# A change to a kernel

A Trainium2 kernel in Tile. Each change is traced through the code before it is run; then its result is given, and at the end why.

## The inputs

From the reference program:

~~~python
kernel_name = 'mk_adj_preln_d4_adj_64_060e91'
~~~

The reference program's inputs, by name, type and shape:

~~~text
x: float32 [4096, 64]
adj: float32 [4096, 4096]
L0_gnn_W: float32 [64, 64]
L0_gnn_b: float32 [64]
L0_gnn_scale: float32 []
L0_gnn_Wq: float32 [64, 64]
L0_gnn_bq: float32 [64]
L0_gnn_scale_q: float32 []
L0_gnn_Wk: float32 [64, 64]
L0_gnn_bk: float32 [64]
L0_gnn_scale_k: float32 []
L0_gnn_att_bias: float32 []
L0_gnn_att_scale: float32 []
L1_gnn_weight: float32 [64, 64]
L1_gnn_bias: float32 [64]
L2_gnn_t: float32 [1]
L3_gnn_W: float32 [64, 128]
~~~

## The kernel

This version passes the check below. Parts that the changes do not touch are left out, as marked.

~~~python
from collections import deque
from contextlib import ExitStack
import concourse.bass as bass
import concourse.tile as tile
from concourse import mybir
from concourse.masks import make_identity
from concourse._compat import with_exitstack
F32 = mybir.dt.float32
BF16 = mybir.dt.bfloat16
FP8 = mybir.dt.float8e4
I16 = mybir.dt.int16
AF = mybir.ActivationFunctionType
ALU = mybir.AluOpType
AX = mybir.AxisListType
I32 = mybir.dt.int32
PSUM = bass.MemoryType.PSUM
N = 4096
D = 64
P = 128
NT = N // P
IB = 512
NIB = N // IB
CI = IB // P
CG = 2
NG = NT // CG
EPS = 1e-5
MAX_NEIGH = 100
V_B, V_BQK, V_BIAS, V_SC = 0, D, 3 * D, 4 * D
NV = 4 * D + 5
W_L, W_QK, W_1, W_X = 0, D, 3 * D, 4 * D
NW = 5 * D
@with_exitstack
def kernel_body(
    ctx: ExitStack,
    tc: tile.TileContext,
    x: bass.AP,
    adjt: bass.AP,
    vecs: bass.AP,
    wts: bass.AP,
    wnb: bass.AP,
    out: bass.AP,
):
    nc = tc.nc
    cpool = ctx.enter_context(tc.tile_pool(name="const", bufs=1))
    bias1 = cpool.tile([P, D], F32, name="bias1")
    nc.scalar.dma_start(out=bias1, in_=vecs[:, V_BIAS : V_BIAS + D].to_broadcast([P, D]))
# ... lines 47 to 65 stand in the diff
    nc.gpsimd.memset(tri, 1.0)
    nc.gpsimd.affine_select(
        out=tri,
        in_=tri,
        compare_op=ALU.is_gt,
        fill=0.0,
        base=0,
        pattern=[[-1, P]],
        channel_multiplier=1,
    )
    after = cpool.tile([P, P], BF16, name="after")
    rest = cpool.tile([P, P], BF16, name="rest")
    diag = tmp.tile([P, P], F32, name="diag")
    nc.vector.tensor_scalar(diag, ident, float(MAX_NEIGH * 128), None, ALU.mult)
    nc.vector.scalar_tensor_tensor(after, tri, -128.0, diag, ALU.mult, ALU.add)
    nc.vector.tensor_scalar(rest, after, -1.0, -128.0, ALU.mult, ALU.add)
    tpool.close()
    exp_s = cpool.tile([P, 3], F32, name="exp_s")
    nc.scalar.activation(exp_s, scal[:, 0:3], AF.Exp)
    att_a = cpool.tile([P, 1], F32, name="att_a")
    att_c = cpool.tile([P, 1], F32, name="att_c")
# ... lines 87 to 93 stand in the diff
    def over_rows(v, r):
        return v.unsqueeze(1).to_broadcast([P, r, v.shape[-1]])
    def model(general):
        sfx = "_g" if general else ""
        stack = ExitStack()
        def pool(name, bufs, on=stack, **kw):
            return on.enter_context(tc.tile_pool(name=name + sfx, bufs=bufs, **kw))
# ... lines 101 to 107 stand in the diff
        def get_mask(mp, ib):
            masks[ib] = mp.tile([P, NT, IB], FP8, name=f"mask{ib}{sfx}")
        def load_mask(ib, g):
            nc.gpsimd.dma_start(out=masks[ib][:, g * CG : (g + 1) * CG, :], in_=adjt[ib, g])
# ... lines 112 to 117 stand in the diff
            if not general:
                for g in range(NG):
# ... lines 120 to 127 stand in the diff
        pe = pool("pe_p", 2, pro_stack, space=PSUM)
        pa = pool("pa_p", 2, pro_stack, space=PSUM)
        v_sb = pro.tile([P, V_BIAS], F32, name="v_sb" + sfx)
        nc.scalar.dma_start(out=v_sb, in_=vecs[:, 0:V_BIAS].to_broadcast([P, V_BIAS]))
        def transposed(pool_, rows, t0, name):
            pt = pe.tile([P, IB], F32, tag="pe", name=f"pt_{name}{sfx}")
            for c in range(CI):
                nc.tensor.transpose(pt[:D, c * P : (c + 1) * P], rows[:, t0 + c, 0:D], ident)
            ht = pool_.tile([D, IB], F32, tag="ht", name=f"ht_{name}{sfx}")
            nc.scalar.copy(ht, pt[:D, :])
            return ht
        def layernorm_relu(pool_, xt, r, to):
            st = pool_.tile([P, r], F32, name="ln_st" + sfx)
            nc.vector.tensor_reduce(st, xt, AX.X, ALU.add)
            nc.vector.tensor_scalar(st, st, -1.0 / D, None, ALU.mult)
            xc = pool_.tile([P, r, D], F32, name="ln_xc" + sfx)
            nc.vector.tensor_tensor(xc, xt, bc(st, r), ALU.add)
            sq = pool_.tile([P, r, D], F32, name="ln_sq" + sfx)
            nc.vector.tensor_tensor(sq, xc, xc, ALU.mult)
            va = pool_.tile([P, r], F32, name="ln_va" + sfx)
            nc.vector.tensor_reduce(va, sq, AX.X, ALU.add)
            nc.vector.tensor_scalar(va, va, 1.0 / D, EPS, ALU.mult, ALU.add)
            nc.scalar.activation(va, va, AF.Sqrt)
            nc.vector.reciprocal(va, va)
            nc.vector.scalar_tensor_tensor(to, xc, 0.0, bc(va, r), ALU.max, ALU.mult)
        def lorentz(tag, t0, r, times, to):
            sq = pro.tile([P, r, D], F32, name=f"{tag}_sq{sfx}")
            nc.vector.tensor_tensor(sq, t0, t0, ALU.mult)
            rr = pro.tile([P, r], F32, name=f"{tag}_rr{sfx}")
            nc.vector.tensor_reduce(rr, sq[:, :, 1:D], AX.X, ALU.add)
            nc.vector.tensor_scalar(rr, rr, 1e-8, None, ALU.max)
            nc.vector.reciprocal(rr, rr)
            sg = pro.tile([P, r], F32, name=f"{tag}_sg{sfx}")
# ... lines 161 to 164 left out
            nc.vector.tensor_tensor(t2, tm, tm, ALU.mult)
            nc.vector.scalar_tensor_tensor(rr, t2, -1.0, rr, ALU.add, ALU.mult)
            nc.scalar.activation(rr, rr, AF.Sqrt)
            nc.vector.tensor_tensor(sq, t0, bc(rr, r), ALU.mult)
            to(tm, sq)
        h0 = pro.tile([P, NT, D], F32, name="h0" + sfx)
        layernorm_relu(pro, x_sb, NT, h0)
        t0 = pro.tile([P, NT, D], F32, name="t0" + sfx)
        for g in range(NT // CI):
            ht = transposed(pro2, h0, g * CI, f"h0_{g}")
            ph = pa.tile([P, CI, D], F32, tag="pa", name=f"ph_{g}{sfx}")
            for c in range(CI):
                nc.tensor.matmul(
                    ph[:, c, :], ht[:, c * P : (c + 1) * P], w_sb[:D, W_L : W_L + D],
                    start=True, stop=True,
                )
            nc.vector.tensor_tensor(
                t0[:, g * CI : (g + 1) * CI, :], ph, over_rows(v_sb[:, V_B : V_B + D], CI), ALU.add
            )
        def times_h(sg, tm):
            nc.vector.tensor_scalar(tm, sg, exp_s[:, 0:1], 1.1, ALU.mult, ALU.add)
        def to_h(tm, sc):
            nc.vector.tensor_copy(fb[:, :, 1:D], sc[:, :, 1:D])
            nc.vector.tensor_copy(fb[:, :, 0], tm)
        lorentz("h", t0, NT, times_h, to_h)
        t1 = pro.tile([P, NT, 2, D], F32, name="t1" + sfx)
        for g in range(NT // CI):
            ht = transposed(pro2, fb, g * CI, f"fb_{g}")
            ph = pa.tile([P, CI, 2 * D], F32, tag="pa", name=f"pqk_{g}{sfx}")
            for c in range(CI):
                nc.tensor.matmul(
                    ph[:, c, :], ht[:, c * P : (c + 1) * P], w_sb[:D, W_QK : W_QK + 2 * D],
                    start=True, stop=True,
                )
            nc.vector.tensor_tensor(
                t1[:, g * CI : (g + 1) * CI, :, :].rearrange("p c s d -> p c (s d)"), ph,
                over_rows(v_sb[:, V_BQK : V_BQK + 2 * D], CI), ALU.add,
            )
        kr = pro.tile([P, NT, D], F32, name="kr" + sfx)
        def times_qk(sg, tm):
            sg2 = sg.rearrange("p (t s) -> p t s", s=2)
            tm2 = tm.rearrange("p (t s) -> p t s", s=2)
            for s in range(2):
                nc.vector.tensor_scalar(
                    tm2[:, :, s], sg2[:, :, s], exp_s[:, 1 + s : 2 + s], 1.1, ALU.mult, ALU.add
                )
        def to_qk(tm, sc):
            tm2 = tm.rearrange("p (t s) -> p t s", s=2)
            sc2 = sc.rearrange("p (t s) d -> p t s d", s=2)
            nc.vector.tensor_copy(fa[:, :, 1:D], sc2[:, :, 0, 1:D])
            nc.vector.tensor_scalar(fa[:, :, 0], tm2[:, :, 0], -1.0, None, ALU.mult)
            nc.vector.tensor_copy(kr[:, :, 1:D], sc2[:, :, 1, 1:D])
            nc.vector.tensor_copy(kr[:, :, 0], tm2[:, :, 1])
        lorentz("qk", t1.rearrange("p t s d -> p (t s) d"), 2 * NT, times_qk, to_qk)
        for g in range(NT // 8):
            pt = pe.tile([P, 4, P], F32, tag="pe", name=f"pk_{g}{sfx}")
            for c in range(4):
                nc.tensor.transpose(
                    pt[:, c, :],
                    kr[:, (g * 4 + c) * 2 : (g * 4 + c) * 2 + 2, :].rearrange("p t d -> p (t d)"),
                    ident,
                )
            nc.scalar.copy(kt[:, g * 4 : (g + 1) * 4, :], pt)
        pro_stack.close()
# ... lines 229 to 244 stand in the diff
            for _ in range(3):
                nc.gpsimd.tensor_tensor(a, y, y, ALU.mult)
                nc.gpsimd.tensor_tensor(a, a, v, ALU.mult)
# ... lines 248 to 296 stand in the diff
        def block(ib):
            return slice(ib * CI, (ib + 1) * CI)
        def load(stream, ib, g, name):
            at = stream.tile([P, CG, IB], F32, tag="at", name=f"{name}_{ib}_{g}{sfx}")
# ... lines 301 to 318 stand in the diff
                )
# ... lines 320 to 361 stand in the diff
            for c in range(CG):
                half = slice(c * D, (c + 1) * D)
                nc.tensor.matmul(
# ... lines 365 to 371 stand in the diff
                nc.vector.tensor_tensor(att, ps, at, ALU.mult)
                nc.vector.tensor_scalar(mask, at, 0.0, None, ALU.not_equal, saturate=False)
            else:
                nc.vector.tensor_tensor(att, ps, mask, ALU.mult)
            return att
        def gather(acc, lhs, g, rhs):
            for c in range(CG):
                t = g * CG + c
                nc.tensor.matmul(
                    acc[c * D : (c + 1) * D, :], lhs[:, t, :], rhs[:, c, :],
                    start=(t == c), stop=(t == NT - CG + c), skip_group_check=True,
                )
        AHEAD = EARLY * NG
# ... lines 385 to 390 stand in the diff
                now = []
                for d in range(2):
                    if k + AHEAD + d < len(todo) and not general:
                        load_mask(*todo[k + AHEAD + d])
# ... lines 395 to 460 stand in the diff
                start=(t == NT - 1 and which is after), stop=True, skip_group_check=True,
            )
        def main_parts(s3, t):
            return s3[:, t, 0:2, :].rearrange("p k d -> p (k d)")
        def low_parts(acc, s3, pair):
            for c, (t, rhs) in enumerate(pair):
                nc.tensor.matmul(
                    acc[c * D : (c + 1) * D, :], s3[:, t, 2, :], rhs,
# ... lines 469 to 549 stand in the diff
                    gather(acc, rows32, g, load(stream2, ib, g, f"at{layer}"))
                return
            for t in ts:
                nc.tensor.matmul(
# ... lines 554 to 644 stand in the diff
                    for d in range(CG):
                        nc.tensor.matmul(
                            pd[:, c : c + 1], at[:, d, c * P : (c + 1) * P], one,
# ... lines 648 to 687 stand in the diff
def kernel(
    x, adj, L0_gnn_W, L0_gnn_b, L0_gnn_scale, L0_gnn_Wq, L0_gnn_bq, L0_gnn_scale_q,
    L0_gnn_Wk, L0_gnn_bk, L0_gnn_scale_k, L0_gnn_att_bias, L0_gnn_att_scale,
    L1_gnn_weight, L1_gnn_bias, L2_gnn_t, L3_gnn_W,
):
    import numpy as np
    import concourse.bacc as bacc
    from concourse.bass_utils import run_bass_kernel_spmd
    def arr(a):
        return np.asarray(a)
    vecs = [
        L0_gnn_b, L0_gnn_bq, L0_gnn_bk, L1_gnn_bias,
        L0_gnn_scale, L0_gnn_scale_q, L0_gnn_scale_k, L0_gnn_att_bias, L0_gnn_att_scale,
    ]
    w3 = arr(L3_gnn_W)
    wnb = np.zeros((D + 1, D + 1), w3.dtype)
    wnb[:D, :D] = w3[:, D:].T
    wnb[D, D] = 1
    arrays = {
        "x_dram": arr(x).reshape(NT, P, D).transpose(1, 0, 2),
        "adjt_dram": arr(adj).reshape(NIB, IB, NG, CG, P).transpose(0, 2, 4, 3, 1),
        "vecs_dram": np.concatenate([arr(v).reshape(-1) for v in vecs]).reshape(1, NV),
        "wts_dram": np.concatenate(
            [
                arr(L0_gnn_W).T, arr(L0_gnn_Wq).T, arr(L0_gnn_Wk).T,
                arr(L1_gnn_weight), w3[:, :D].T,
            ],
            axis=1,
        ),
        "wnb_dram": wnb,
    }
    arrays = {k: np.ascontiguousarray(v) for k, v in arrays.items()}
    nc = bacc.Bacc("TRN2", target_bir_lowering=False, num_devices=1)
    args = [
        nc.dram_tensor(k, v.shape, mybir.dt.from_np(v.dtype), kind="ExternalInput").ap()
        for k, v in arrays.items()
    ]
    args.append(nc.dram_tensor("out_dram", (P, NT, D), F32, kind="ExternalOutput").ap())
# ... lines 726 to 730 left out
~~~

## The check

Each version is built for the chip and then run in the instruction-level simulator with its race detector on. The run must end, and the outputs must be finite and agree with the reference within bounds. A version can fail by a data race, a semaphore race, a deadlock, NaN or inf, wrong values, a read of memory that it has not written, or a refusal by the build. The simulator fills memory that was never written with NaN and refuses most reads of bytes that still belong to an earlier tile. Tile gives a tile its slot at its first write; tiles of one tag take their slots in the order in which the code first writes them, while other ready work may be reordered; a deadlock over slots is found when the kernel is built.

## Change 1, to the kernel above

~~~diff
--- before.py
+++ after.py
@@ -47,19 +47,20 @@
     scal = cpool.tile([P, 5], F32, name="scal")
     nc.scalar.dma_start(out=scal, in_=vecs[:, V_SC : V_SC + 5].to_broadcast([P, 5]))
     w_sb = cpool.tile([P, NW], F32, name="w_sb")
-    wnb_sb = cpool.tile([P, D], F32, name="wnb_sb")
+    wxn_sb = cpool.tile([P, 2, D], F32, name="wxn_sb")
     for s in range(2):
         half = slice(s * D, (s + 1) * D)
         nc.scalar.dma_start(out=w_sb[half, :], in_=wts)
-        nc.scalar.dma_start(out=wnb_sb[half, :], in_=wnb[0:D, 0:D])
+        nc.scalar.dma_start(out=wxn_sb[half, 0, :], in_=wts[:, W_X : W_X + D])
+        nc.scalar.dma_start(out=wxn_sb[half, 1, :], in_=wnb[0:D, 0:D])
     one = cpool.tile([P, 1], F32, name="one")
     nc.vector.memset(one, 1.0)
-    unstep = cpool.tile([P, 1], F32, name="unstep")
-    nc.vector.memset(unstep, -1.0 / 128)
     eps = cpool.tile([P, 1], F32, name="eps")
     nc.vector.memset(eps, EPS)
     ident = cpool.tile([P, P], F32, name="ident")
     make_identity(nc, ident)
+    unstep = cpool.tile([P, 3], F32, name="unstep")
+    nc.vector.tensor_scalar(unstep, ident[:, 0 : 2 * 32 + 1 : 32], -1.0 / 128, None, ALU.mult)
     tpool = ExitStack()
     tmp = tpool.enter_context(tc.tile_pool(name="tmp", bufs=1))
     tri = tmp.tile([P, P], F32, name="tri")
@@ -87,7 +88,7 @@
     nc.vector.reciprocal(att_a, scal[:, 4:5])
     nc.vector.tensor_scalar(att_a, att_a, 2.0, None, ALU.mult)
     nc.vector.tensor_tensor(att_c, att_a, scal[:, 3:4], ALU.add)
-    odd = cpool.tile([P, NIB * NG], F32, name="odd")
+    odd = cpool.tile([P, NIB * NT], F32, name="odd")
     UNIT = 2.0 ** (127 - MAX_NEIGH)
     def bc(col, r):
         return col.unsqueeze(2).to_broadcast([P, r, D])
@@ -101,7 +102,7 @@
         main = pool("main", 1)
         x_sb = main.tile([P, NT, D], F32, name="x_sb" + sfx)
         fa = main.tile([P, NT, D], F32, name="fa" + sfx)
-        degs = main.tile([P, NT], F32, name="degs" + sfx)
+        rdegs = main.tile([P, NT], F32, name="rdegs" + sfx)
         nc.sync.dma_start(out=x_sb, in_=x)
         order0 = tuple(reversed(range(NIB)))
         masks = {}
@@ -112,6 +113,8 @@
         EARLY = 3
         parts = pool("parts", 1)
         s3a = parts.tile([P, NT, 3, D], BF16, name="s3a" + sfx)
+        epi = pool("epi", 1)
+        pm = pool("pm", 1, space=PSUM)
         mp0 = pool("mask_a", 1, side="right")
         for ib in order0[:EARLY]:
             get_mask(mp0, ib)
@@ -120,8 +123,8 @@
                     load_mask(ib, g)
         l0 = ExitStack()
         kpool = pool("kpool", 1, l0)
+        fb = kpool.tile([P, NT, D], F32, name="fb" + sfx)
         kt = kpool.tile([P, NT // 2, P], F32, name="kt" + sfx)
-        fb = kpool.tile([P, NT, D], F32, name="fb" + sfx)
         pro_stack = ExitStack()
         pro = pool("pro", 1, pro_stack, side="right")
         pro2 = pool("pro2", 2, pro_stack, side="right")
@@ -229,16 +232,36 @@
         mp1 = pool("mask_b", 1, side="right")
         for ib in order0[EARLY:]:
             get_mask(mp1, ib)
-        def thirds(epi, h, s3, rows, tag):
-            res = epi.tile([P, CI, D], F32, tag="res", name=f"res{tag}{sfx}")
+        def rows_tile(name, tag, on=epi, bufs=1, dtype=F32):
+            return on.tile([P, CI, D], dtype, tag=name, name=f"{name}{tag}{sfx}", bufs=bufs)
+        def small(name, tag):
+            return epi.tile([P, CI], F32, tag=name, name=f"{name}{tag}{sfx}")
+        def evacuated(ib, acc, layer, scale=1.0, vector=False):
+            asb = epi.tile([P, IB], F32, tag="asb", name=f"asb{layer}_{ib}{sfx}", bufs=3)
+            if vector:
+                nc.vector.tensor_scalar(asb, acc, scale, None, ALU.mult)
+            elif scale != 1.0:
+                nc.scalar.activation(asb, acc, AF.Copy, scale=scale)
+            else:
+                nc.scalar.copy(asb, acc)
+            return asb
+        def turned(asb, on, name, tag):
+            pt = on.tile([P, CI, P], F32, tag=name, name=f"pt{tag}{sfx}")
+            for c in range(CI):
+                nc.tensor.transpose(pt[:, c, :], asb[:, c * P : (c + 1) * P], ident)
+            return pt
+        def halves_summed(to, pt):
+            nc.vector.tensor_reduce(
+                to, pt.rearrange("p c (s d) -> p c d s", s=2), AX.X, ALU.add
+            )
+        def thirds(h, s3, rows, tag):
+            res = rows_tile("res", tag)
             nc.gpsimd.tensor_copy(s3[:, rows, 0, :], h)
             nc.gpsimd.tensor_tensor(res, h, s3[:, rows, 0, :], ALU.subtract)
             nc.gpsimd.tensor_copy(s3[:, rows, 1, :], res)
             nc.gpsimd.tensor_tensor(s3[:, rows, 2, :], res, s3[:, rows, 1, :], ALU.subtract)
-        def small(epi, name, tag):
-            return epi.tile([P, CI], F32, tag=name, name=f"{name}{tag}{sfx}")
-        def rsqrt(epi, v, tag):
-            y, a = small(epi, "rs_y", tag), small(epi, "rs_a", tag)
+        def rsqrt(v, tag):
+            y, a = small("rs_y", tag), small("rs_a", tag)
             nc.vector.tensor_scalar(
                 y.bitcast(I32), v.bitcast(I32), -0.5, 1597463007.0, ALU.mult, ALU.add
             )
@@ -248,49 +271,45 @@
                 nc.gpsimd.tensor_scalar(a, a, -0.5, 1.5, ALU.mult, ALU.add)
                 nc.gpsimd.tensor_tensor(y, y, a, ALU.mult)
             return y
-        def norm(epi, rows, st, h, tag, table):
-            nst = small(epi, "nst", tag)
-            nc.vector.tensor_scalar(nst, st, -1.0 / D, None, ALU.mult)
-            junk = epi.tile([P, CI, D], BF16, tag="junk", name=f"junk{tag}{sfx}")
-            va = small(epi, "va", tag)
-            for c in range(CI):
-                nc.scalar.activation(
-                    junk[:, c, :], x_sb[:, rows.start + c, :], AF.Square,
-                    bias=nst[:, c : c + 1], accum_out=va[:, c : c + 1],
-                )
-            yield
+        def norm(rows, h, tag, table):
+            xr = x_sb[:, rows, :]
+            st = small("st", tag)
+            nc.vector.tensor_reduce(st, xr, AX.X, ALU.add)
+            nc.vector.tensor_scalar(st, st, -1.0 / D, None, ALU.mult)
+            yield
+            xc = rows_tile("xc", tag)
+            nc.gpsimd.tensor_tensor(xc, xr, bc(st, CI), ALU.add)
+            yield
+            sq = rows_tile("sq", tag)
+            nc.scalar.activation(sq, xc, AF.Square)
+            yield
+            va = small("va", tag)
+            nc.vector.tensor_reduce(va, sq, AX.X, ALU.add)
             if table:
-                rs = small(epi, "rs", tag)
+                yield
+                rs = small("rs", tag)
                 nc.scalar.activation(rs, va, AF.Sqrt, bias=eps, scale=1.0 / D)
+                yield
                 nc.vector.reciprocal(rs, rs)
             else:
-                nc.gpsimd.tensor_scalar(va, va, 1.0 / D, EPS, ALU.mult, ALU.add)
-                rs = rsqrt(epi, va, "n" + tag)
-            yield
-            nb = small(epi, "nb", tag)
-            nc.vector.tensor_tensor(nb, nst, rs, ALU.mult)
-            yield
-            for c in range(CI):
-                nc.scalar.activation(
-                    h[:, c, :], x_sb[:, rows.start + c, :], AF.Relu,
-                    bias=nb[:, c : c + 1], scale=rs[:, c : c + 1],
-                )
-        def add_rows(epi, rows, y, by, tag):
-            st = small(epi, "st", tag)
-            for c in range(CI):
-                xr = x_sb[:, rows.start + c, :]
-                nc.vector.scalar_tensor_tensor(
-                    xr, y[:, c, :], by(c), xr, ALU.mult, ALU.add, accum_out=st[:, c : c + 1]
-                )
-            return st
+                nc.vector.tensor_scalar(va, va, 1.0 / D, EPS, ALU.mult, ALU.add)
+                rs = rsqrt(va, tag)
+                yield
+                yield
+            nc.vector.scalar_tensor_tensor(h, xc, 0.0, bc(rs, CI), ALU.max, ALU.mult)
+            yield
         jobs = deque()
-        def step(n=1):
-            for _ in range(n):
-                if jobs:
-                    try:
-                        next(jobs[0])
-                    except StopIteration:
-                        jobs.popleft()
+        def push(job, lag):
+            jobs.append([job, lag])
+        def step():
+            for job in list(jobs):
+                if job[0] is not None and next(job[0], jobs) is jobs:
+                    job[0] = None
+                job[1] -= 1
+                if job[1] > 0:
+                    break
+            while jobs and jobs[0][0] is None and jobs[0][1] <= 0:
+                jobs.popleft()
         def drain():
             while jobs:
                 step()
@@ -301,18 +320,17 @@
             nc.sync.dma_start(out=at, in_=adjt[ib, g])
             return at
         work = pool("work0", 1, l0)
-        epi0 = pool("epi0", 1, l0)
-        stream0 = pool("stream0", 2, l0) if general else None
+        stream0 = pool("stream0", 1, l0) if general else None
         pp = pool("pp0", 3, l0, space=PSUM)
         pa0 = pool("pa0", 1, l0, space=PSUM)
-        pe0 = pool("pe0", 1, l0, space=PSUM)
         qts = {}
         def queries(ib):
             qd = work.tile([P, CI, 2, D], F32, tag="qd", name=f"qd_{ib}{sfx}")
             for s in range(2):
                 nc.gpsimd.tensor_copy(qd[:, :, s, :], fa[:, block(ib), :])
-            yield
-            pt = pe0.tile([P, CI, P], F32, tag="pe", name=f"pq_{ib}{sfx}")
+            for _ in range(9):
+                yield
+            pt = pm.tile([P, CI, P], F32, tag="pr", name=f"pq_{ib}{sfx}")
             for c in range(CI):
                 nc.tensor.transpose(
                     pt[:, c, :], qd[:, c, :, :].rearrange("p s d -> p (s d)"), ident
@@ -320,42 +338,34 @@
             qt = work.tile([P, IB], F32, tag="qt", name=f"qt_{ib}{sfx}", bufs=2)
             nc.scalar.copy(qt, pt.rearrange("p c i -> p (c i)"))
             qts[ib] = qt
-        def rows0(ib, acc):
-            tag, epi = f"0_{ib}", epi0
+        def rows0(ib, asb):
+            tag = f"0_{ib}"
             rows = block(ib)
-            asb = epi.tile([P, IB], F32, tag="asb", name=f"asb{tag}{sfx}", bufs=1)
-            nc.scalar.copy(asb, acc)
-            yield
-            pt = pe0.tile([P, CI, P], F32, tag="pe", name=f"pr{tag}{sfx}")
-            for c in range(CI):
-                nc.tensor.transpose(pt[:, c, :], asb[:, c * P : (c + 1) * P], ident)
-            yield
-            low = epi.tile([P, CI, D], F32, tag="prod", name=f"low{tag}{sfx}", bufs=1)
-            nc.scalar.copy(low, pt[:, :, D : 2 * D])
-            sup = epi.tile([P, CI, D], F32, tag="sup", name=f"sup{tag}{sfx}")
-            nc.vector.tensor_tensor(sup, pt[:, :, 0:D], low, ALU.add)
-            yield
-            sq = epi.tile([P, CI, D], F32, tag="junk", name=f"sq{tag}{sfx}")
+            yield
+            yield
+            pt = turned(asb, pm, "pr", tag)
+            yield
+            sup = rows_tile("sup", tag)
+            halves_summed(sup, pt)
+            yield
+            sq = rows_tile("sq", tag)
             nc.scalar.activation(sq, sup, AF.Square)
-            inn = small(epi, "inn", tag)
-            nc.vector.tensor_reduce(inn, sq[:, :, 1:D], AX.X, ALU.add)
-            yield
-            nc.vector.tensor_tensor(inn, inn, sq[:, :, 0], ALU.subtract)
+            yield
+            inn = small("inn", tag)
+            nc.vector.tensor_reduce(inn, sq, AX.X, ALU.add)
+            nc.vector.scalar_tensor_tensor(inn, sq[:, :, 0], -2.0, inn, ALU.mult, ALU.add)
             nc.vector.scalar_tensor_tensor(inn, inn, -1.0, inn, ALU.mult, ALU.max)
             nc.vector.tensor_scalar(inn, inn, 1e-8, None, ALU.max)
-            rs = rsqrt(epi, inn, "i" + tag)
-            yield
-            yield
-            yield
-            st = add_rows(epi, rows, sup, lambda c: rs[:, c : c + 1], tag)
+            rs = rsqrt(inn, tag)
+            nc.gpsimd.tensor_tensor(sup, sup, bc(rs, CI), ALU.mult)
+            nc.gpsimd.tensor_tensor(x_sb[:, rows, :], x_sb[:, rows, :], sup, ALU.add)
+            yield
             yield
             h = fa[:, rows, :]
-            yield from norm(epi, rows, st, h, tag, False)
-            yield
-            thirds(epi, h, s3a, rows, tag)
+            yield from norm(rows, h, tag, False)
+            thirds(h, s3a, rows, tag)
             nc.gpsimd.tensor_tensor(
-                x_sb[:, rows, :], x_sb[:, rows, :],
-                over_rows(bias1, CI), ALU.add,
+                x_sb[:, rows, :], x_sb[:, rows, :], over_rows(bias1, CI), ALU.add
             )
         def scores(ib, g):
             ps = pp.tile([P, CG, IB], F32, tag="pp", name=f"ps_{ib}_{g}{sfx}")
@@ -365,7 +375,9 @@
                     ps[:, c, :], kt[half, g, :], qts[ib][half, :], start=True, stop=True
                 )
             nc.scalar.activation(ps, ps, AF.Sigmoid, bias=att_c, scale=att_a)
-            att = work.tile([P, CG, IB], F32, tag="att", name=f"att_{ib}_{g}{sfx}", bufs=2 if general else 4)
+            att = work.tile(
+                [P, CG, IB], F32, tag="att", name=f"att_{ib}_{g}{sfx}", bufs=2 if general else 3
+            )
             mask = masks[ib][:, g * CG : (g + 1) * CG, :]
             if general:
                 at = load(stream0, ib, g, "at0")
@@ -385,6 +397,7 @@
         with tc.manual_schedule():
             for _ in queries(order0[0]):
                 pass
+            asking = iter(())
             todo = [(ib, g) for ib in order0 for g in range(NG)]
             acc, late = None, []
             for k in range(0, len(todo) + 2, 2):
@@ -395,66 +408,84 @@
                     if k < len(todo):
                         now.append((*todo[k + d], scores(*todo[k + d])))
                     step()
+                    next(asking, None)
                 for ib, g, att in late:
                     if g == 0:
                         acc = pa0.tile([P, IB], F32, tag="pa", name=f"acc0_{ib}{sfx}")
                         if ib > 0:
-                            jobs.append(queries(ib - 1))
+                            asking = queries(ib - 1)
                     gather(acc, fb, g, att)
                     if g == NG - 1:
-                        jobs.append(rows0(ib, acc))
-                        step()
+                        push(rows0(ib, evacuated(ib, acc, 0)), 10)
                 late = now
-            drain()
+            if general:
+                drain()
         l0.close()
+        s3b = ck = None
+        if not general:
+            late_parts = pool("parts_b", 1)
+            s3b = late_parts.tile([P, NT, 3, D], BF16, name="s3b")
+            ck = pool("ck", 1)
         l1 = ExitStack()
-        late_parts = pool("parts_b", 1)
-        s3b = late_parts.tile([P, NT, 3, D], BF16, name="s3b" + sfx)
         work1 = pool("work1", 1, l1)
-        epi1 = pool("epi1", 1, l1)
-        stream1 = None if general else pool("stream1", 2, l1)
         pc = pool("pc", 1, l1, space=PSUM)
         pa1 = pool("pa1", 1, l1, space=PSUM)
-        pe1 = pool("pe1", 1, l1, space=PSUM)
-        def check_tile(k, stream):
-            ib, g = divmod(k, NG)
-            at = load(stream, ib, g, "atc")
-            flat = at.rearrange("p c i -> p (c i)")
+        checks = deque(() if general else range(NIB * NT))
+        def check():
+            if not checks:
+                return
+            k = checks.popleft()
+            ib, t = divmod(k, NT)
+            at = ck.tile([P, IB], F32, tag="ck", name=f"ck_{k}", bufs=4)
+            nc.sync.dma_start(out=at, in_=adjt[ib, t // CG][:, t % CG, :])
             nc.vector.scalar_tensor_tensor(
-                flat, flat, 0.0, flat, ALU.not_equal, ALU.not_equal, accum_out=odd[:, k : k + 1]
-            )
-        checks = deque(() if general else range(NIB * NG))
-        def check(stream):
-            if checks:
-                check_tile(checks.popleft(), stream)
-        def rows1(ib, asb, csb, lane):
-            tag, epi = f"1_{ib}", epi1
+                at, at, 0.0, at, ALU.not_equal, ALU.not_equal, accum_out=odd[:, k : k + 1]
+            )
+        def flagged(flag):
+            bad = small("bad", "")[:, 0:1]
+            nc.vector.tensor_reduce(bad, odd, AX.X, ALU.add)
+            yield
+            yield
+            pf = pm.tile([P, CI], F32, tag="pr", name="pf")
+            nc.tensor.matmul(pf[0:1, 0:1], bad, one, start=True, stop=True)
+            yield
+            nc.vector.tensor_scalar(flag, pf[0:1, 0:1], 1.0, None, ALU.min)
+        def rows1(ib, asb):
+            tag = f"1_{ib}"
             rows = block(ib)
-            pt = pe1.tile([P, CI, D], F32, tag="pr", name=f"pr{tag}{sfx}")
+            xr = x_sb[:, rows, :]
+            yield
+            pt = pm.tile([P, CI, D], F32, tag="pr", name=f"pr{tag}{sfx}")
             for c in range(CI):
                 nc.tensor.matmul(
                     pt[:, c, :], asb[:, c * P : (c + 1) * P], w_sb[:, W_1 : W_1 + D],
                     start=True, stop=True,
                 )
             yield
-            st = add_rows(epi, rows, pt, lambda c: 1.0, tag)
+            nc.vector.tensor_tensor(xr, xr, pt, ALU.add)
             yield
             h = fa[:, rows, :]
-            yield from norm(epi, rows, st, h, tag, True)
-            yield
-            thirds(epi, h, s3b, rows, tag)
-            nc.vector.scalar_tensor_tensor(
-                x_sb[:, rows, :], h, -0.1, x_sb[:, rows, :], ALU.mult, ALU.add
-            )
-            yield
-            if csb is not None:
-                pd = pe1.tile([P, CI], F32, tag="pd", name=f"pd_{ib}")
-                for c in range(CI):
-                    nc.tensor.matmul(
-                        pd[:, c : c + 1], csb[lane : lane + 1, c * P : (c + 1) * P], unstep[lane : lane + 1, :],
-                        start=True, stop=True,
-                    )
-                nc.vector.tensor_scalar(degs[:, rows], pd, 1.0, None, ALU.max)
+            yield from norm(rows, h, tag, True)
+            if not general:
+                thirds(h, s3b, rows, tag)
+            nc.vector.scalar_tensor_tensor(xr, h, -0.1, xr, ALU.mult, ALU.add)
+        csb = None
+        if not general:
+            csb = work1.tile([P, IB], F32, name="csb")
+            nc.gpsimd.memset(csb, 0.0)
+        def degrees_of(blocks):
+            yield
+            n = len(blocks)
+            pd = pm.tile([P, CI, n], F32, tag="pr", name=f"pd_{blocks[0]}")
+            for c in range(CI):
+                nc.tensor.matmul(
+                    pd[:, c, :], csb[:, c * P : (c + 1) * P], unstep[:, 0:n], start=True, stop=True
+                )
+            yield
+            rows = slice(blocks[0] * CI, (blocks[-1] + 1) * CI)
+            to = rdegs[:, rows].rearrange("p (s c) -> p s c", s=n)
+            nc.vector.tensor_scalar(to, pd.rearrange("p c s -> p s c"), 1.0, None, ALU.max)
+            nc.vector.reciprocal(rdegs[:, rows], rdegs[:, rows])
         def count(cnt, ib, t, which):
             nc.tensor.matmul(
                 cnt, which, masks[ib][:, t, :],
@@ -469,81 +500,92 @@
                     start=False, stop=False, skip_group_check=True,
                 )
         BATCH = 4
+        GROUPS = ((0, 1, 2), (3, 4, 5), (6, 7))
+        def relu(w, cnt, cols, vector):
+            if vector:
+                nc.vector.tensor_scalar(w[:, cols], cnt[:, cols], 0.0, None, ALU.max)
+            else:
+                nc.scalar.activation(w[:, cols], cnt[:, cols], AF.Relu)
+        def weights(blocks, cnts, t):
+            ws = []
+            whole, left, right = slice(0, IB), slice(0, IB // 2), slice(IB // 2, IB)
+            for s, (cnt, ib) in enumerate(zip(cnts, blocks)):
+                w = work1.tile([P, IB], I16, tag=f"w{s}", name=f"w_{ib}_{t}{sfx}", bufs=BATCH + 1)
+                if len(blocks) == 3 and s < 2:
+                    relu(w, cnt, whole, s == 1)
+                else:
+                    relu(w, cnt, left, False)
+                    relu(w, cnt, right, True)
+                ws.append(w.bitcast(BF16))
+            return ws
         with tc.manual_schedule():
-            for blocks in ((0, 1, 2), (3, 4, 5), (6, 7)):
+            accs = {}
+            def products(blocks, t, ws):
+                if t == NT - 1:
+                    for s, ib in enumerate(blocks):
+                        accs[ib] = pa1.tile([P, IB], F32, tag=f"pa{s}", name=f"acc1_{ib}{sfx}")
+                for ib, w in zip(blocks, ws):
+                    nc.tensor.matmul(
+                        accs[ib], main_parts(s3a, t), w, start=(t == NT - 1), stop=False,
+                        skip_group_check=True,
+                    )
+                if t == 0:
+                    for s, ib in enumerate(blocks):
+                        push(rows1(ib, evacuated(ib, accs[ib], 1, UNIT, s == 1)), 7)
+                    if general:
+                        drain()
+            late = None
+            for blocks in GROUPS:
                 cnts = [
                     pc.tile([P, IB], F32, tag=f"pc{s}", name=f"cnt_{ib}{sfx}")
                     for s, ib in enumerate(blocks)
                 ]
-                accs, lows, late = None, [], None
-                def products(t, ws):
-                    for acc, w in zip(accs, ws):
-                        nc.tensor.matmul(
-                            acc, main_parts(s3a, t), w, start=(t == NT - 1), stop=False,
-                            skip_group_check=True,
-                        )
-                    lows.append((t, ws))
+                lows = []
                 for t in reversed(range(NT)):
                     for cnt, ib in zip(cnts, blocks):
                         count(cnt, ib, t, after)
-                    ws = []
-                    for s, (cnt, ib) in enumerate(zip(cnts, blocks)):
-                        w = work1.tile(
-                            [P, IB], I16, tag=f"w{s}", name=f"w_{ib}_{t}{sfx}", bufs=BATCH + 2
-                        )
-                        if s == 1:
-                            nc.vector.tensor_scalar(w, cnt, 0.0, None, ALU.max)
-                        else:
-                            nc.scalar.activation(w, cnt, AF.Relu)
-                        ws.append(w.bitcast(BF16))
+                    ws = weights(blocks, cnts, t)
                     if late is not None:
-                        if accs is None:
-                            accs = [
-                                pa1.tile([P, IB], F32, tag=f"pa{s}", name=f"acc1_{ib}{sfx}")
-                                for s, ib in enumerate(blocks)
-                            ]
                         products(*late)
                     for cnt, ib in zip(cnts, blocks):
                         if t > 0 or not general:
                             count(cnt, ib, t, rest)
+                    if t == 0 and not general:
+                        for s, cnt in enumerate(cnts):
+                            lane = slice(32 * s, 32 * s + 1)
+                            if s == 1:
+                                nc.vector.tensor_copy(csb[lane, :], cnt[lane, :])
+                            else:
+                                nc.scalar.copy(csb[lane, :], cnt[lane, :])
+                        push(degrees_of(blocks), 3)
+                    lows.append((t, ws))
                     if len(lows) == BATCH:
-                        for s, acc in enumerate(accs):
+                        for s, ib in enumerate(blocks):
                             for b in range(0, BATCH, 2):
-                                low_parts(acc, s3a, [(u, ws_[s]) for u, ws_ in lows[b : b + 2]])
-                        lows.clear()
-                    late = (t, ws)
-                    if t % 3:
-                        check(stream1)
+                                low_parts(accs[ib], s3a, [(u, ws_[s]) for u, ws_ in lows[b : b + 2]])
+                        lows = []
+                    late = (blocks, t, ws)
+                    if len(blocks) == 3 or t % 2:
+                        check()
                     step()
-                products(*late)
-                for s, acc in enumerate(accs):
-                    for b in range(0, BATCH, 2):
-                        low_parts(acc, s3a, [(u, ws_[s]) for u, ws_ in lows[b : b + 2]])
-                csb = None
-                if not general:
-                    csb = epi1.tile([P, IB], F32, tag="csb", name=f"csb_{blocks[0]}")
-                for s, (ib, acc) in enumerate(zip(blocks, accs)):
-                    if not general:
-                        lane = slice(32 * s, 32 * s + 1)
-                        nc.scalar.copy(csb[lane, :], cnts[s][lane, :])
-                    asb = epi1.tile([P, IB], F32, tag="asb", name=f"asb1_{ib}{sfx}", bufs=3)
-                    if s == 1:
-                        nc.vector.tensor_scalar(asb, acc, UNIT, None, ALU.mult)
-                    else:
-                        nc.scalar.activation(asb, acc, AF.Copy, scale=UNIT)
-                    jobs.append(rows1(ib, asb, csb, 32 * s))
-            if general:
-                drain()
-            if not general:
-                drain()
+            products(*late)
         l1.close()
         l2 = ExitStack()
         epi2 = pool("epi2", 1, l2)
-        f2 = pool("f2", 1, l2)
-        fb = f2.tile([P, NT, D], F32, name="fb2" + sfx)
-        stream2 = pool("stream2", 2, l2)
-        pa2 = pool("pa2", 3, l2, space=PSUM)
-        pe2 = pool("pe2", 1, l2, space=PSUM)
+        stream2 = own_sb = v_sb3 = None
+        if general:
+            stream2 = pool("stream2", 2, l2)
+            own_sb = epi2.tile([P, NT, D], F32, name="own" + sfx)
+            v_sb3 = epi2.tile([P, NT, D], F32, name="v3" + sfx)
+        pa2 = pool("pa2", 4, l2, space=PSUM)
+        pm2 = pool("pm2", 1, l2, space=PSUM)
+        beats = [0]
+        def beat():
+            step()
+            beats[0] += 1
+            check()
+            if beats[0] % 6 == 0:
+                check()
         def products23(acc, ib, ts, s3, rows32, layer):
             if general:
                 for g in range(NG):
@@ -554,91 +596,98 @@
                     acc, main_parts(s3, t), masks[ib][:, t, :],
                     start=(t == 0), stop=False, skip_group_check=True,
                 )
-                if t % 2:
-                    step()
+                if t % 4 == 3:
+                    beat()
             for t in ts[::2]:
                 low_parts(acc, s3, [(u, masks[ib][:, u, :]) for u in (t, t + 1)])
-        def sums(layer, s3, rows32, done):
+                if t % 8 == 6:
+                    beat()
+        def sums(layer, s3, rows32, done, lead, split):
             def start(ib, ts):
                 acc = pa2.tile([P, IB], F32, tag="pa", name=f"acc{layer}_{ib}{sfx}")
                 products23(acc, ib, ts, s3, rows32, layer)
                 return acc
-            first, rest_ = list(range(24)), list(range(24, NT))
-            begun = {} if general else {ib: start(ib, first) for ib in range(2)}
-            if not general:
-                for ib, acc in begun.items():
-                    products23(acc, ib, rest_, s3, rows32, layer)
-                    done(ib, acc)
+            if general:
+                lead = 0
+            begun = [start(ib, list(range(split))) for ib in range(lead)]
             for ib in range(NIB):
-                if ib not in begun:
-                    done(ib, start(ib, list(range(NT))))
-                for _ in range(4):
-                    check(stream2)
-        def rows2(ib, acc):
-            tag, epi = f"2_{ib}", epi2
+                if ib < lead:
+                    acc = begun[ib]
+                    products23(acc, ib, list(range(split, NT)), s3, rows32, layer)
+                else:
+                    acc = start(ib, list(range(NT)))
+                done(ib, acc)
+                if general:
+                    drain()
+        def rows2(ib, asb):
+            tag = f"2_{ib}"
             rows = block(ib)
-            h = fa[:, rows, :]
-            asb = epi.tile([P, IB], F32, tag="asb", name=f"asb{tag}{sfx}", bufs=2)
-            nc.scalar.copy(asb, acc)
-            yield
-            pt = pe2.tile([P, CI, 2, D], F32, tag="pr", name=f"pr{tag}{sfx}")
-            for c in range(CI):
-                nc.tensor.transpose(
-                    pt[:, c, :, :].rearrange("p s d -> p (s d)"), asb[:, c * P : (c + 1) * P], ident
-                )
-            yield
-            prod = epi.tile([P, CI, 2, D], F32, tag="prod", name=f"prod{tag}{sfx}", bufs=2)
-            for s in range(2):
-                nc.vector.tensor_tensor(prod[:, :, s, :], pt[:, :, s, :], h, ALU.mult)
-            outer = small(epi, "inn", tag)
+            xr, h = x_sb[:, rows, :], fa[:, rows, :]
+            yield
+            yield
+            pt = turned(asb, pm2, "pt", tag)
+            yield
+            prod = epi2.tile([P, CI, 2, D], F32, tag="prod", name=f"prod{tag}{sfx}")
+            nc.vector.tensor_tensor(
+                prod, pt.rearrange("p c (s d) -> p c s d", s=2),
+                h.unsqueeze(2).to_broadcast([P, CI, 2, D]), ALU.mult,
+            )
+            yield
+            outer = small("inn", tag)
             nc.vector.tensor_reduce(
                 outer, prod.rearrange("p c s d -> p c (s d)"), AX.X, ALU.add
             )
             nc.vector.tensor_scalar(outer, outer, -0.01, 1.0, ALU.mult, ALU.add)
             yield
-            st = small(epi, "st", tag)
+            nc.gpsimd.tensor_tensor(xr, xr, bc(outer, CI), ALU.add)
+            yield
+            h3 = rows_tile("sup", tag)
+            yield from norm(rows, h3, tag, True)
+            pt = pm2.tile([P, CI, P], F32, tag="ph", name=f"ph{tag}{sfx}")
+            for c in range(CI // 2):
+                nc.tensor.transpose(
+                    pt[:, c, :], h3[:, 2 * c : 2 * c + 2, :].rearrange("p c d -> p (c d)"), ident
+                )
+            yield
+            ht = epi2.tile([P, CI // 2, P], F32, tag="ht", name=f"ht{tag}{sfx}")
+            nc.scalar.copy(ht, pt[:, 0 : CI // 2, :])
+            yield
+            pn = [
+                pm2.tile([P, 2 * CI, D], F32, tag=t, name=f"pn{tag}_{t}{sfx}") for t in ("pt", "ph")
+            ]
             for c in range(CI):
-                xr = x_sb[:, rows.start + c, :]
-                nc.scalar.activation(
-                    xr, xr, AF.Identity, bias=outer[:, c : c + 1], accum_out=st[:, c : c + 1]
-                )
-            yield
-            h3 = fb[:, rows, :]
-            yield from norm(epi, rows, st, h3, tag, True)
-            yield
-            thirds(epi, h3, s3a, rows, tag)
-        def rows3(ib, acc):
-            tag, epi = f"3_{ib}", epi2
+                s, k = c % 2, c // 2
+                half = slice(s * D, (s + 1) * D)
+                nc.tensor.matmul(
+                    pn[s][:, 2 * k : 2 * k + 2, :].rearrange("p s d -> p (s d)"), ht[half, k, :],
+                    wxn_sb[half, :, :].rearrange("p s d -> p (s d)"), start=True, stop=True,
+                )
+            yield
+            own = (own_sb if general else fa)[:, rows, :]
+            v = v_sb3[:, rows, :] if general else rows_tile("v", tag, epi2)
+            for s in range(2):
+                nc.scalar.copy(own[:, s::2, :], pn[s][:, 0 : CI : 2, :])
+                nc.scalar.copy(v[:, s::2, :], pn[s][:, 1 : CI : 2, :])
+            yield
+            if not general:
+                thirds(v, s3a, rows, tag)
+        def rows3(ib, asb):
+            tag = f"3_{ib}"
             rows = block(ib)
-            asb = epi.tile([P, IB], F32, tag="asb", name=f"asb{tag}{sfx}", bufs=2)
-            nc.scalar.copy(asb, acc)
-            pt = pe2.tile([P, IB], F32, tag="pr", name=f"ph{tag}{sfx}")
-            for c in range(CI):
-                nc.tensor.transpose(pt[:D, c * P : (c + 1) * P], fb[:, rows.start + c, :], ident)
-            ht = epi.tile([D, IB], F32, tag="ht", name=f"ht{tag}{sfx}", bufs=2)
-            nc.scalar.copy(ht, pt[:D, :])
-            yield
-            pn = pe2.tile([P, 2, CI, D], F32, tag="pn", name=f"pn{tag}{sfx}")
-            for c in range(CI):
-                cols = slice(c * P, (c + 1) * P)
-                nc.tensor.matmul(
-                    pn[:, 0, c, :], ht[:, cols], w_sb[:D, W_X : W_X + D], start=True, stop=True
-                )
-                nc.tensor.matmul(pn[:, 1, c, :], asb[:, cols], wnb_sb, start=True, stop=True)
-            yield
-            rdeg = small(epi, "inn", tag)
-            nc.vector.reciprocal(rdeg, degs[:, rows])
-            own = epi.tile([P, CI, D], F32, tag="sup", name=f"own{tag}{sfx}")
-            nc.scalar.copy(own, pn[:, 0, :, :])
-            y = epi.tile([P, CI, D], F32, tag="y", name=f"y{tag}{sfx}", bufs=2)
-            for c in range(CI):
-                nc.vector.scalar_tensor_tensor(
-                    y[:, c, :], pn[:, 1, c, :], rdeg[:, c : c + 1], own[:, c, :], ALU.mult, ALU.add
-                )
+            yield
+            yield
+            pt = turned(asb, pm2, "pt", tag)
+            yield
+            y = rows_tile("y", tag, epi2, 2)
+            halves_summed(y, pt)
+            nc.vector.tensor_tensor(y, y, bc(rdegs[:, rows], CI), ALU.mult)
+            yield
+            own = (own_sb if general else fa)[:, rows, :]
+            nc.vector.tensor_tensor(y, y, own, ALU.add)
             nc.vector.scalar_tensor_tensor(y, y, 0.0, x_sb[:, rows, :], ALU.max, ALU.add)
             nc.sync.dma_start(out=out[:, rows, :], in_=y)
         def degrees(ib):
-            pd = pe2.tile([P, CI], F32, tag="pr", name=f"pdg_{ib}")
+            pd = pm2.tile([P, CI], F32, tag="pt", name=f"pdg_{ib}")
             for g in range(NG):
                 at = load(stream2, ib, g, "atd")
                 for c in range(CI):
@@ -648,40 +697,31 @@
                             start=(g == 0 and c == 0 and d == 0), stop=(g == NG - 1 and d == CG - 1),
                             skip_group_check=True,
                         )
-            nc.vector.tensor_scalar(degs[:, block(ib)], pd, 1.0, None, ALU.max)
+            to = rdegs[:, block(ib)]
+            nc.vector.tensor_scalar(to, pd, 1.0, None, ALU.max)
+            nc.vector.reciprocal(to, to)
         flag = None
         with tc.manual_schedule():
             def done2(ib, acc):
-                jobs.append(rows2(ib, acc))
-                step()
-                if general:
-                    drain()
+                push(rows2(ib, evacuated(ib, acc, 2)), 8)
             def done3(ib, acc):
-                jobs.append(rows3(ib, acc))
-                step()
-                if general:
-                    drain()
-            sums(2, s3b, fa, done2)
-            drain()
+                nonlocal flag
+                push(rows3(ib, evacuated(ib, acc, 3)), 1)
+                if ib == NIB - 2 and not general:
+                    while checks:
+                        check()
+                    flag = cpool.tile([1, 1], I32, name="flag")
+                    push(flagged(flag), 1)
+            sums(2, s3b, fa, done2, 3, 24)
             if general:
                 for ib in range(NIB):
                     degrees(ib)
-            sums(3, s3a, fb, done3)
-            if not general:
-                while checks:
-                    check(stream2)
-                bad = epi2.tile([P, 1], F32, tag="bad", name="bad")
-                nc.vector.tensor_reduce(bad, odd, AX.X, ALU.add)
-                pf = pe2.tile([P, CI], F32, tag="pr", name="pf")
-                nc.tensor.matmul(pf[0:1, 0:1], bad, one, start=True, stop=True)
-                flag = cpool.tile([1, 1], I32, name="flag")
-                nc.vector.tensor_scalar(flag, pf[0:1, 0:1], 1.0, None, ALU.min)
+            sums(3, s3a, v_sb3, done3, 3, 28)
             drain()
         l2.close()
         stack.close()
         return flag
-    flag = cpool.tile([1, 1], I32, name="flag")
-    nc.vector.memset(flag, 1)
+    flag = model(False)
     any_odd = nc.values_load(flag[0:1, 0:1], min_val=0, max_val=1)
     with tc.If(any_odd > 0):
         model(True)
~~~

### Trace

1. Hunks in order.
   - Constants: `wxn_sb` [P,2,D], `unstep` [P,3] cut from `ident`, `odd` [P,256].
   - Pools: `rdegs`; `epi` and PSUM `pm` now live for the whole model; `fb`/`kt` swapped.
   - Helpers: `evacuated`, `turned`, `halves_summed`, new `norm`, `push`/`step` with lags.
   - Layer 0: `queries` and `rows0` share tag `pr`; `att` has 3 slots.
   - Layer 1: `ck`, `rows1`, one `csb`, `degrees_of`, split relu, `w` with 5 slots, no fast-path drain.
   - Layers 2 and 3: four `pa2` slots, `pt`/`ph`, leads and splits, `v` in `s3a`, `own` in `fa`.
   - End: `flag = model(False)`, so the fast path runs first.

2. PSUM banks. Prologue: pe 2 + pa 2 + pm 1 = 5. Layer 0: `pp` is 4096 B, so 3×2, plus pa0 1, plus pm 1 = 8. Layer 1: 3+3+1 = 7. Layers 2 and 3: 4+2+1 = 7. All fit.

3. SBUF is close, so bytes are added with 32 B padding.
   - const: 256+32+1280+512+32+32+512+32+256+256+32+32+32+1024+32 = 4352.
   - main 16512, `s3a` 12288.
   - epi: asb 6144, four row tiles 4096, seven smalls 224 = 10464.
   - masks 8×16384 = 131072. Base 174688.
   - Layer 0 adds 16384+18432: 209504.
   - Layer 1 adds 12288 (`s3b`) + 8192 (`ck`) + 2048 (`csb`) + 15360 (`w`): 212576.
   - Layer 2 is 174688+12288+8192+6144 = 201312.
   The Trainium skill's SBUF page gives 224 KiB less 16 KiB, 212992 B. Layer 1 fits by a few hundred bytes, which leaves some doubt.

4. Can `queries` write `pr` (one slot) while `rows0` still has a read to come? `rows0` is pushed at the end of iteration k=16(j+1). Its steps 1 and 2 fall in the next iteration, at whose end `asking` is set. Step 3 transposes and step 4 reduces. `queries` touches `pr` on its 10th `next`, beside job step 12. Twelve `next` calls occur before the scores of the next block, so `qts` is set in time. No slot cycle.

5. `rows1` lags by 7, so the second job starts on step 7 of the first. `pr` is used in steps 2 and 3, `xc` 5 to 9, `sq` 6 and 7, `rs` 8 and 9, `res` 10. The second job's `xc` is first written on step 11 of the first. `degrees_of` with lag 3 uses `pr` in steps 2 and 3, and `rows1` reaches it later. Clean.

6. Layer 1 loop. At t=31 there are counts and `w`; at t=30 `products` of 31 makes `accs` with start. At t=28 `lows` holds four entries and low parts for 28 are added before its main part; the group is already started, so order does not matter. At t=0 the low parts run, then the next iteration or the final `products(*late)` adds main 0 and evacuates. `w` has five slots; at most four earlier tiles of a tag hold pending reads when a new one is written. `rows0(0)`, about 13 steps, writes `s3a` rows 0..3 well before iteration t=2 reads row 3. Closed.

7. Degrees: `ident[:, 0:65:32]` gives columns 0, 32, 64, scaled by -1/128. So column s picks lane 32s of `csb`; other lanes are zeroed by memset or hold finite old counts times 0. The rearranges match blocks of four columns. Right values.

8. Who reads `csb` last? It lives in `work1`, on `l1`. For blocks (6,7) `push(degrees_of(blocks), 3)` is followed by one `step()`, which runs only to the first yield. Then comes `l1.close()`, and the matmul on `csb` is issued at the first beat of layer 2. Is the memory overwritten? `epi2` may reuse it, but its first write is `prod` in `rows2` step 4. The first lead takes 27 beats and the matmul is issued on beat 1. `prod` waits for the transposes in `turned`, later on TensorE than the matmul, and the skill says matmuls complete in program order. The bytes are intact and ordered by that chain. Whether the builder objects to a use after close does not show here; this stays a risk.

9. Layer 2 split: the first three blocks use t<24, and `rows1(6)`, `rows1(7)` finish by about beat 18 of 27, before t≥24 is read. `rows2` has 17 steps at lag 8, so jobs are at least 7 steps apart. `pt` is held in steps 3–4 and 15–16, residues 3,4 and 1,2 mod 7; `ph` in 13–14 and 15–16, residues 6,0 and 1,2. No overlap. `asb` with 3 slots: reads at 3, 10, 17; the fourth evacuation is at 18. Closed.

10. Layer 3: are rows 24..27 of `s3a` written in time? Pushes fall at 0,3,6,18,30,42,54,66. `rows2(6)` runs 55 to 71. `sums(3)` starts at 66 and makes six beats up to t=23, reaching 72, before t=24 is read. Block 7 ends at 83; t=28 is read after 30 beats, at 96. The margin is one beat, and it holds.

11. `rows2` matmuls: `ht[half]` and `wxn_sb[half]` both start at 0 or 64; the two row tiles write to separate tiles `pt` and `ph`, meeting the skill's row-tile rule. Indices 0,2 give own and 1,3 give v, for chunks 2k+s. `own` replaces `fa` only in step 16, after h was read in step 4. In the general path `own_sb` and `v_sb3` are separate. GpSimd touches only SBUF in the new lines.

12. Math: full sum minus 2·sq0 equals the old inner product. Aggregating h3·Wn before dividing by degree is the same linear map. Math aside: `odd` has 256 columns, all filled before `flagged`; `flag` is written by its fourth step, inside the final drain, before `values_load`.

13. Weighing: no certain fault follows from the printed lines. The riskiest access is the `csb` read after `l1.close()`, closed by its issue on the first layer-2 beat, ahead of every `epi2` write; next comes the margin of a few hundred bytes. The forecast is a pass, with doubt on that read.

Verdict before the run: it passes the check (chance of passing: 66 in 100).

### Result

The version passed the check. It also gave the right result on a Trainium2 chip.

## Why change 1 passed

A near version failed with a data race:

~~~text
PsumBankConflict: PSUM bank conflict (core 0): PE WRITE(pn2_0_4858) and the earlier PE WRITE(pn2_0_4858) both use PSUM bank 5, partitions 0-31, and nothing orders them: the earlier instruction is PE instruction #3287 and engine PE is only synchronized with PE instructions through #3262. PSUM collision: two Tensor Engine matmuls from different row tiles (stationary operands at SBUF partitions 0 and 64, tiling mode 64x128) write the same PSUM bank quadrant (partitions 0-127 and 0-127) without ordering. The PE array runs different row tiles of one tiling mode concurrently; on trn2 this is NRT error 1004 (PSUM_COLLISION) at 4 or more fp32 columns per matmul and silently wrong sums at 1-2 columns [cut]
~~~

From that version to this one:

~~~diff
--- before.py
+++ after.py
@@ -644,5 +644,5 @@
             h3 = rows_tile("sup", tag)
             yield from norm(rows, h3, tag, True)
-            pt = pm2.tile([P, CI // 2, P], F32, tag="ph", name=f"ph{tag}{sfx}")
+            pt = pm2.tile([P, CI, P], F32, tag="ph", name=f"ph{tag}{sfx}")
             for c in range(CI // 2):
                 nc.tensor.transpose(
@@ -651,18 +651,22 @@
             yield
             ht = epi2.tile([P, CI // 2, P], F32, tag="ht", name=f"ht{tag}{sfx}")
-            nc.scalar.copy(ht, pt)
-            yield
-            pn = pm2.tile([P, CI, 2, D], F32, tag="pt", name=f"pn{tag}{sfx}")
+            nc.scalar.copy(ht, pt[:, 0 : CI // 2, :])
+            yield
+            pn = [
+                pm2.tile([P, 2 * CI, D], F32, tag=t, name=f"pn{tag}_{t}{sfx}") for t in ("pt", "ph")
+            ]
             for c in range(CI):
-                half = slice(c % 2 * D, (c % 2 + 1) * D)
-                nc.tensor.matmul(
-                    pn[:, c, :, :].rearrange("p s d -> p (s d)"), ht[half, c // 2, :],
+                s, k = c % 2, c // 2
+                half = slice(s * D, (s + 1) * D)
+                nc.tensor.matmul(
+                    pn[s][:, 2 * k : 2 * k + 2, :].rearrange("p s d -> p (s d)"), ht[half, k, :],
                     wxn_sb[half, :, :].rearrange("p s d -> p (s d)"), start=True, stop=True,
                 )
             yield
             own = (own_sb if general else fa)[:, rows, :]
-            nc.scalar.copy(own, pn[:, :, 0, :])
             v = v_sb3[:, rows, :] if general else rows_tile("v", tag, epi2)
-            nc.scalar.copy(v, pn[:, :, 1, :])
+            for s in range(2):
+                nc.scalar.copy(own[:, s::2, :], pn[s][:, 0 : CI : 2, :])
+                nc.scalar.copy(v[:, s::2, :], pn[s][:, 1 : CI : 2, :])
             yield
             if not general:
~~~

The likeliest place to break was the set of four projection matmuls in `rows2`. `ht[half, k, :]` starts at partition 0 for even `c` and at 64 for odd `c`, so the matmuls alternate between two row tiles.

The near version wrote all four into one `pn` tile, `[P, CI, 2, D]` F32. That is 4·2·64·4 = 2048 B, exactly one bank. Its run stopped on two PE writes to `pn2_0_4858` in bank 5, with stationary operands at partitions 0 and 64 and nothing ordering them. The PSUM skill page and the message give the same rule: different row tiles of one tiling mode may not write the same PSUM bank quadrant without ordering. Disjoint columns do not help.

Here `pn` is a list of two tiles with tags `"pt"` and `"ph"`, and `pn[s]` with `s = c % 2` sends each row tile to its own. Each `[P, 2 * CI, D]` tile is 2048 B, a whole bank, and two live tiles never share one. The indices stay consistent: `2 * k : 2 * k + 2` holds the own and neighbour parts of chunk 2k+s, and the copies through `own[:, s::2, :]` and `v[:, s::2, :]` put them back. `ph` is free by then, because `ht` was copied from it one step earlier.

The trace in hindsight. Step 11 decided it: the row tiles "write to separate tiles `pt` and `ph`".

These side statements are false, none harmful. Step 6, "about 13 steps": `rows0` ends on its 14th, in iteration t=18, still ahead of t=2. Step 8, "The first lead takes 27 beats": one lead takes 6+3 = 9, and the three take 27. Step 9, "No overlap": the residues mod 7 cover only jobs 7 steps apart. By the pushes in step 10, `rows2(4)` to `rows2(7)` start at 31, 43, 55 and 67, which is 12 apart, so steps 15–16 of one fall on steps 3–4 of the next and both want the single `pt` slot. The later transposes have to wait for the older job's `pn` copies, and the pass shows that this wait resolves. Step 12, "inside the final drain": `flagged` is pushed before block 7 starts, and its fourth step falls within that block's 12 beats.

The byte sum of 212576 recounts correctly. The result settles that the margin of a few hundred bytes is accepted and that the builder allows the `csb` read after `l1.close()`.

To carry over. When a change splits stationary operands between partitions 0 and 64, check that matmuls of different row tiles of one tiling mode write different PSUM banks or different quadrants of one bank, or are ordered by a wait or an explicit drain; disjoint columns in one bank quadrant are not enough.
